# A change to a kernel

A Trainium2 kernel in Tile for eight cores. Each change is traced through the code before it is run; then its result is given, and at the end why.

## The reference

~~~python
import numpy as np
import jax
import jax.numpy as jnp
def _softmax(x, axis=-1):
    return jax.nn.softmax(x, axis=axis)
def _gelu(x):
    return jax.nn.gelu(x, approximate=True)
def _silu(x):
    return jax.nn.silu(x)
def _sigmoid(x):
    return jax.nn.sigmoid(x)
def _layernorm(x, axis=-1, eps=1e-05):
    m = jnp.mean(x, axis=axis, keepdims=True)
    v = jnp.var(x, axis=axis, keepdims=True)
    return (x - m) / jnp.sqrt(v + eps)
def _scatter_add(tgt, idx, src, axis=0):
    return tgt.at[idx].add(src)
def _segment_sum(src, seg, n):
    return jax.ops.segment_sum(src, seg, n)
kernel_name = 'mk_seq_postln_d1_jaxref_r8_9d4fdf'
def setup_float32(seed: int=0):
    np.random.seed(seed)
    _w = jnp.asarray
    def _L0_attn_setup():
        import jax, jax.numpy as jnp
        import numpy as np
        B, T, C = (2, 256, 256)
        N_HEAD = 16
        HS = C // N_HEAD
        D_LATENT = C // 2
        key = jax.random.key(0)
        ks = jax.random.split(key, 7)
        s = 0.02
        return {'x': jax.random.normal(ks[0], (B, T, C), dtype=jnp.float32), 'Wq': jax.random.normal(ks[1], (C, C), dtype=jnp.float32) * s, 'Wc': jax.random.normal(ks[2], (C, D_LATENT), dtype=jnp.float32) * s, 'Wk': jax.random.normal(ks[3], (D_LATENT, C), dtype=jnp.float32) * s, 'Wv': jax.random.normal(ks[4], (D_LATENT, C), dtype=jnp.float32) * s, 'Wo': jax.random.normal(ks[5], (C, C), dtype=jnp.float32) * s, 'bo': jnp.zeros((C,), dtype=jnp.float32)}
    _L0_attn_in = _L0_attn_setup()
    def _L0_ffn_setup():
        import jax, jax.numpy as jnp
        import numpy as np
        H, I, E = (256, 512, 8)
        B, S = (2, 256)
        key = jax.random.key(0)
        ks = jax.random.split(key, 5)
        scale = 0.02
        return {'hidden_states': jax.random.normal(ks[0], (B, S, H), dtype=jnp.float32), 'router_w': jax.random.normal(ks[1], (H, E), dtype=jnp.float32) * scale, 'gate_w': jax.random.normal(ks[2], (E, H, I), dtype=jnp.float32) * scale, 'up_w': jax.random.normal(ks[3], (E, H, I), dtype=jnp.float32) * scale, 'down_w': jax.random.normal(ks[4], (E, I, H), dtype=jnp.float32) * scale}
    _L0_ffn_in = _L0_ffn_setup()
    _d = {'L0_attn_x': _L0_attn_in['x'], 'L0_attn_Wq': _L0_attn_in['Wq'], 'L0_attn_Wc': _L0_attn_in['Wc'], 'L0_attn_Wk': _L0_attn_in['Wk'], 'L0_attn_Wv': _L0_attn_in['Wv'], 'L0_attn_Wo': _L0_attn_in['Wo'], 'L0_attn_bo': _L0_attn_in['bo'], 'L0_ffn_router_w': _L0_ffn_in['router_w'], 'L0_ffn_gate_w': _L0_ffn_in['gate_w'], 'L0_ffn_up_w': _L0_ffn_in['up_w'], 'L0_ffn_down_w': _L0_ffn_in['down_w']}
    _x0 = _d['L0_attn_x']
    _d['L0_attn_x'] = jax.random.normal(jax.random.fold_in(jax.random.key(0), 1), (4, 512, 256), dtype=_x0.dtype)
    del _x0
    return _d
def reference_float32(L0_attn_x, L0_attn_Wq, L0_attn_Wc, L0_attn_Wk, L0_attn_Wv, L0_attn_Wo, L0_attn_bo, L0_ffn_router_w, L0_ffn_gate_w, L0_ffn_up_w, L0_ffn_down_w):
    def _L0_attn_ref(x, Wq, Wc, Wk, Wv, Wo, bo):
        import jax, jax.numpy as jnp
        import numpy as np
        B, T, C = (2, 256, 256)
        N_HEAD = 16
        HS = C // N_HEAD
        D_LATENT = C // 2
        b, t, c = x.shape
        q = x @ Wq
        c_latent = x @ Wc
        k = c_latent @ Wk
        v = c_latent @ Wv
        q = q.reshape(b, t, N_HEAD, HS).transpose(0, 2, 1, 3)
        k = k.reshape(b, t, N_HEAD, HS).transpose(0, 2, 1, 3)
        v = v.reshape(b, t, N_HEAD, HS).transpose(0, 2, 1, 3)
        scale = 1.0 / jnp.sqrt(jnp.asarray(HS, dtype=x.dtype))
        scores = jnp.einsum('bhqd,bhkd->bhqk', q, k) * scale
        causal = jnp.tril(jnp.ones((t, t), dtype=bool))
        scores = jnp.where(causal, scores, jnp.finfo(scores.dtype).min)
        attn = jax.nn.softmax(scores, axis=-1)
        y = jnp.einsum('bhqk,bhkd->bhqd', attn, v)
        y = y.transpose(0, 2, 1, 3).reshape(b, t, c)
        return y @ Wo + bo
    def _L0_ffn_ref(hidden_states, router_w, gate_w, up_w, down_w):
        import jax, jax.numpy as jnp
        import numpy as np
        H, I, E = (256, 512, 8)
        B, S = (2, 256)
        hidden_shape = hidden_states.shape
        x = hidden_states.reshape(-1, hidden_shape[-1])
        route = jax.nn.sigmoid(x @ router_w)
        max_ind = jnp.argmax(route, axis=1)
        max_prob = jnp.take_along_axis(route, max_ind[:, None], axis=1)
        out = jnp.zeros_like(x)
        num_experts = gate_w.shape[0]
        for e in range(num_experts):
            mask = (max_ind == e)[:, None]
            h = jax.nn.silu(x @ gate_w[e]) * (x @ up_w[e])
            out = out + jnp.where(mask, h @ down_w[e], 0.0)
        out = out * max_prob
        return out.reshape(hidden_shape)
    x = L0_attn_x
    x = _layernorm(x + _L0_attn_ref(x, L0_attn_Wq, L0_attn_Wc, L0_attn_Wk, L0_attn_Wv, L0_attn_Wo, L0_attn_bo), axis=-1)
    x = _layernorm(x + _L0_ffn_ref(x, L0_ffn_router_w, L0_ffn_gate_w, L0_ffn_up_w, L0_ffn_down_w), axis=-1)
    return x
_drawn_inputs = setup_float32
def setup_float32(seed=0):
    import zlib
    import numpy as np
    out = dict(_drawn_inputs(seed))
    spreads = {'L0_attn_bo': (0.0, 0.1)}
    factors = {'L0_attn_Wq': 8.0,
     'L0_attn_Wc': 8.0,
     'L0_attn_Wk': 8.0,
     'L0_attn_Wv': 8.0,
     'L0_attn_Wo': 8.0,
     'L0_ffn_router_w': 4.152,
     'L0_ffn_gate_w': 3.899,
     'L0_ffn_up_w': 3.86,
     'L0_ffn_down_w': 3.86}
    for name, (base, spread) in spreads.items():
        noise = np.random.default_rng([zlib.crc32(name.encode()), seed]).standard_normal(out[name].shape)
        drawn = base * np.exp(spread * noise) if base else spread * noise
        out[name] = jnp.asarray(drawn.astype(out[name].dtype))
    for name, factor in factors.items():
        out[name] = (out[name] * factor).astype(out[name].dtype)
    return out
def setup_inputs():
    return {k: jnp.asarray(v).astype(jnp.bfloat16) for k, v in setup_float32(0).items()}
def reference(**inputs):
    out = reference_float32(**{k: v.astype(jnp.float32) for k, v in inputs.items()})
    return jax.tree.map(lambda v: v.astype(jnp.bfloat16), out)
~~~

## The kernel

This version passes the check below.

~~~python
import contextlib
import concourse.bass as bass
from concourse import mybir
BF = mybir.dt.bfloat16
F16 = mybir.dt.float16
F32 = mybir.dt.float32
F32R = mybir.dt.float32r
ACT = mybir.ActivationFunctionType
ALU = mybir.AluOpType
AX = mybir.AxisListType
NEG = -1.0e30
SHIFT = -26.0
def input_shard_spec():
    return {"L0_attn_x": (("core_a", "core_b"), None, None)}
def kernel(tc, ins, outs):
    nc = tc.nc
    with contextlib.ExitStack() as es:
        es.enter_context(tc.manual_schedule())
        body(tc, nc, ins, outs, es)
def body(tc, nc, ins, outs, es):
    x_in = ins["L0_attn_x"]
    out = outs[0]
    const = es.enter_context(tc.sbuf_pool(name="const", bufs=1))
    work = es.enter_context(tc.sbuf_pool(name="work", bufs=2))
    ps = es.enter_context(tc.psum_pool(name="ps", bufs=1))
    def bank(tag, shape, dtype=F32):
        return ps.tile(shape, dtype, name=tag, tag=tag, bufs=1)
    cb = ["c0", "c1"]
    iota = lambda ap, pattern, base=0, cm=0: nc.gpsimd.iota(ap, pattern=pattern, base=base, channel_multiplier=cm, allow_small_or_imprecise_dtypes=True)
    xn = const.tile([128, 4, 256], BF, name="xn")
    wc = const.tile([128, 2, 128], BF, name="wc")
    wq = const.tile([128, 2, 256], BF, name="wq")
    wk = const.tile([128, 256], BF, name="wk")
    wv = const.tile([128, 256], BF, name="wv")
    wo = const.tile([128, 2, 256], BF, name="wo")
    wr = const.tile([128, 2, 8], BF, name="wr")
    boT = const.tile([128, 2], BF, name="boT")
    bo = const.tile([128, 256], BF, name="bo")
    xr = const.tile([128, 2, 256], BF, name="xr")
    wod = const.tile([128, 4, 256], BF, name="wod")
    two = lambda w: w.rearrange("(k p) c -> p k c", p=128)
    nc.sync.dma_start(out=xn[:], in_=x_in[0].rearrange("(t p) c -> p t c", p=128))
    nc.scalar.dma_start(out=wc[:], in_=two(ins["L0_attn_Wc"][:, :]))
    nc.sync.dma_start(out=wq[:], in_=two(ins["L0_attn_Wq"][:, :]))
    nc.scalar.dma_start(out=wo[:], in_=two(ins["L0_attn_Wo"][:, :]))
    nc.sync.dma_start(out=wk[:], in_=ins["L0_attn_Wk"][:, :])
    nc.scalar.dma_start(out=wr[:], in_=two(ins["L0_ffn_router_w"][:, :]))
    nc.sync.dma_start(out=wv[:], in_=ins["L0_attn_Wv"][:, :])
    par_s = nc.sync.partition_id() % 2
    nc.sync.dma_start(out=xr[:], in_=x_in[0].rearrange("(t p two) c -> p two t c", two=2, p=128)[:, bass.ds(par_s, 1)].rearrange("p o t c -> p (o t) c"))
    for u in range(2):
        for s_ in range(2):
            nc.sync.dma_start(out=wod[64 * u + 32 * s_:64 * u + 32 * s_ + 32], in_=ins["L0_attn_Wo"][:, :].rearrange("(q u p) c -> u p q c", u=2, p=32)[u])
    nc.sync.dma_start(out=boT[:], in_=ins["L0_attn_bo"][:].rearrange("(k p) -> p k", p=128), allow_slow_non_contiguous=True)
    nc.sync.dma_start(out=bo[:], in_=ins["L0_attn_bo"][:].partition_broadcast(128))
    gw, uw, dw = [], [], []
    for e in range(8):
        g_ = const.tile([128, 2, 512], BF, name=f"gw{e}")
        u_ = const.tile([128, 2, 512], BF, name=f"uw{e}")
        d_ = const.tile([128, 4, 256], BF, name=f"dw{e}")
        nc.sync.dma_start(out=g_[:], in_=two(ins["L0_ffn_gate_w"][e]))
        nc.sync.dma_start(out=u_[:], in_=two(ins["L0_ffn_up_w"][e]))
        nc.sync.dma_start(out=d_[:], in_=two(ins["L0_ffn_down_w"][e]))
        gw.append(g_); uw.append(u_); dw.append(d_)
    ones = const.tile([128, 128], BF, name="ones")
    one1 = const.tile([128, 1], BF, name="one1")
    io = const.tile([128, 128], F32, name="io")
    ident = const.tile([128, 128], BF, name="ident")
    identf = const.tile([128, 128], F32, name="identf")
    VS = const.tile([128, 4, 8, 2, 2, 2, 2, 16], F32R, name="VS")
    nc.vector.memset(one1[:], 1.0)
    warm = bank("h0", [128, 512])
    def heat(n, cols=512):
        for _ in range(n):
            nc.tensor.matmul(warm[:, 0:cols], one1[:].to_broadcast([128, 128]), one1[:].to_broadcast([128, cols]), start=True, stop=True)
    heat(5)
    iota(io[:], [[1, 128]], cm=-1)
    vsv = lambda j, den: VS[:].bitcast(F32)[:, :, :, j, den].rearrange("p t h s j d -> p (t h) s j d")
    nc.vector.memset(vsv(0, 1)[:, :, :, 0, :], 1.0)
    nc.vector.tensor_scalar(ident[:], io[:], 0.0, None, ALU.is_equal)
    nc.vector.memset(ones[:], 1.0)
    nc.vector.memset(vsv(1, 1)[:, :, :, 1, :], 1.0)
    par_v = nc.vector.partition_id() % 2
    c01 = const.tile([128, 2], F32, name="c01")
    nc.gpsimd.memset(c01[:, 0:1], 0.0)
    nc.gpsimd.memset(c01[:, 1:2], 1.0)
    iod = const.tile([128, 4, 2, 16], F32, name="iod")
    iota(iod[:], [[0, 4], [-1, 2], [0, 16]])
    iom = const.tile([128, 2, 128], F32, name="iom")
    for r in range(4):
        iota(iom[32 * r:32 * r + 32], [[-64, 2], [1, 128]], cm=-2)
    for j in range(2):
        z_ = VS[:].bitcast(F32)[:, :, :, j].rearrange("p t h n s j d -> p (t h) (n s) j d")
        nc.gpsimd.memset(z_[:, :, :, 1 - j, :], 0.0)
    par = const.tile([128, 1], F32, name="par")
    nc.vector.tensor_copy(par[:], c01[:, bass.ds(par_v, 1)])
    maskt = const.tile([128, 2, 128], BF, name="maskt")
    nc.vector.tensor_scalar(maskt[:], iom[:], par[:], NEG, ALU.is_gt, ALU.mult)
    dupm = const.tile([128, 1], F32, name="dupm")
    dupj = const.tile([128, 128], F32, name="dupj")
    nc.vector.scalar_tensor_tensor(dupj[:], iod[:].rearrange("p a b c -> p (a b c)"), 1.0, ident[:], ALU.mult, ALU.mult, accum_out=dupm[:])
    onem = const.tile([128, 128], BF, name="onem")
    nc.gpsimd.memset(onem[:], 1.0 / 256)
    xT = const.tile([128, 2, 512], BF, name="xT")
    xTq = const.tile([128, 2, 256], BF, name="xTq")
    chi = const.tile([128, 512], BF, name="chi")
    clo = const.tile([128, 512], BF, name="clo")
    K1 = [const.tile([128, 512], BF, name=f"k1_{g}") for g in range(4)]
    K2 = [const.tile([128, 512], BF, name=f"k2_{g}") for g in range(4)]
    Qt = [const.tile([128, 2, 256], BF, name=f"q_{g}") for g in range(2)]
    Q = [Qt[g // 2][:, g % 2] for g in range(4)]
    wqd = const.tile([128, 2, 16, 2, 16], BF, name="wqd")
    wkd = const.tile([128, 16, 2, 16], BF, name="wkd")
    woT = const.tile([128, 2, 8, 2, 32], BF, name="woT")
    woD = const.tile([128, 4, 264], F32, name="woD")
    wrh = const.tile([128, 2, 8], BF, name="wrh")
    wrl = const.tile([128, 2, 8], BF, name="wrl")
    wrc = const.tile([128, 2, 8], F32, name="wrc")
    bos = const.tile([128, 256], BF, name="bos")
    pts = [bank(f"v{k}", [128, 512], BF) for k in range(2)]
    for k in range(2):
        for t in range(4):
            nc.tensor.transpose(pts[k][:, 128 * t:128 * t + 128], xn[:, t, 128 * k:128 * k + 128], ident[:])
    heat(1)
    nc.scalar.copy(xT[:, 0, :], pts[0][:])
    nc.vector.tensor_copy(xT[:, 1, :], pts[1][:])
    pc = bank("c1", [128, 512])
    for k in range(2):
        nc.tensor.matmul(pc[:], wc[:, k, :], xT[:, k, :], start=(k == 0), stop=(k == 1))
    pwt = bank("c0", [128, 2, 256], BF)
    for k in range(2):
        for kk in range(2):
            nc.tensor.transpose(pwt[:, kk, 128 * k:128 * k + 128], wo[:, k, 128 * kk:128 * kk + 128], ident[:])
    nc.scalar.copy(chi[:], pc[:])
    for dd in range(2):
        nc.vector.tensor_copy(wqd[:, :, :, dd, :], wq[:].rearrange("p k (h d) -> p k h d", d=16))
    nc.vector.tensor_copy(xTq[:], xT[:].rearrange("p k (i two) -> p two k i", two=2)[:, bass.ds(par_v, 1)].rearrange("p o k i -> p (o k) i"))
    for dd in range(2):
        nc.vector.tensor_copy(wkd[:, :, dd, :], wk[:].rearrange("p (h d) -> p h d", d=16))
    nc.vector.tensor_sub(clo[:], pc[:], chi[:])
    wsl = lambda w_, g: w_[:, 4 * g:4 * g + 4].rearrange("p h a d -> p (h a d)")
    def q_mm(pq, gp):
        for gi in range(2):
            for k in range(2):
                nc.tensor.matmul(pq[:, gi], wsl(wqd[:, k], 2 * gp + gi), xTq[:, k, :], start=(k == 0), stop=(k == 1))
    def k_mm(pk, g, part):
        nc.tensor.matmul(pk, wsl(wkd, g), (chi, clo)[part][:], start=(part == 0), stop=(part == 1), skip_group_check=True)
    def k_evac(pk, g):
        nc.scalar.copy(K1[g][:], pk)
        nc.vector.tensor_sub(K2[g][:], pk, K1[g][:])
    qh = [const.tile([128, 2, 256], BF, name=f"qh{i}") for i in range(2)]
    PO = {1: 0, 0: 192, 3: 448}
    slow = []
    def scores(items):
        for w_ in (K1, K2):
            for dst, h, j in items:
                g, r = divmod(h, 4)
                rs = slice(32 * r, 32 * r + 32)
                nc.tensor.matmul(dst, w_[g][rs, 128 * j:128 * j + 128], Q[g][rs, 64 * j:256], start=(w_ is K1), stop=False, skip_group_check=True)
        for f in range(2):
            for dst, h, j in items:
                rs = slice(32 * (h % 4), 32 * (h % 4) + 32)
                nc.tensor.matmul(dst[:, 32 * f:32 * f + 32], maskt[rs, f, :], ident[rs, rs], start=False, stop=(f == 1 and not slow), skip_group_check=True)
        for nm in slow:
            for dst, h, j in items:
                for t in range(2):
                    a, z = max(64 * j, 128 * t), 128 * t + 128
                    if a < z:
                        nc.tensor.matmul(dst[:, a - 64 * j:z - 64 * j], nm[:, t, h:h + 1].to_broadcast([128, 128]), ident[:, a - 128 * t:z - 128 * t], start=False, stop=nm is slow[-1], skip_group_check=True)
    P = [const.tile([128, 4, 512], F32R, name=f"P{i}") for i in range(2)]
    P2 = [const.tile([128, 4, 2, 128], F32R, name=f"P2_{i}") for i in range(2)]
    yq = const.tile([128, 4, 256], F32, name="yq")
    den = const.tile([128, 4, 256], F32, name="den")
    rec = const.tile([128, 4, 256], F32, name="rec")
    dsum = const.tile([128, 256], F32, name="dsum")
    rsum = const.tile([128, 256], F32, name="rsum")
    drm = const.tile([128, 2], F32, name="drm")
    expo = lambda dst, src: nc.scalar.activation(dst, src, ACT.Exp, bias=0.0 if slow else SHIFT, scale=0.25)
    def s_kt2(half, u):
        st = [bank(cb[b], [128, 512]) for b in range(2)]
        for gi in range(2):
            scores([(st[b][:, 128 * gi:128 * gi + 128], 4 * (2 * half + gi) + 2 * u + b, 2) for b in range(2)])
        return st
    def e_kt2(half, u, st):
        for b in range(2):
            expo(P2[half][:, 2 * u + b], st[b][:, 0:256].rearrange("p (g c) -> p g c", c=128))
    def s_main(g, u):
        st = [bank(f"h{2 * u + b}", [128, 512]) for b in range(2)]
        for j in (1, 0, 3):
            scores([(st[b][:, PO[j]:PO[j] + 256 - 64 * j], 4 * g + 2 * u + b, j) for b in range(2)])
        return st
    def e_main(g, u, st):
        for b in range(2):
            expo(P[g % 2][:, 2 * u + b], st[b][:])
    def av(g, u, bankt):
        acc_ = bankt[:, u if bankt.shape[1] == 2 else 0]
        n = 0
        for j in (0, 1, 3, 2):
            for b in range(2):
                h = 4 * g + 2 * u + b
                rhs = P2[g // 2][:, 2 * u + b, g % 2] if j == 2 else P[g % 2][:, 2 * u + b, PO[j]:PO[j] + 256 - 64 * j]
                nc.tensor.matmul(acc_[:, 64 * j:256], VS[:, j, h // 2, h % 2].rearrange("p n s j d -> p (n s j d)"), rhs, start=(n == 0), stop=(n == 7), skip_group_check=True)
                n += 1
    def den_copy(g, u, vb):
        nc.scalar.copy(den[64 * u:64 * u + 64, g], vb[64:128, u])
    def den_inv(g, u=None, vb=None):
        if u is None:
            nc.vector.reciprocal(rec[:, g], den[:, g])
        else:
            nc.vector.reciprocal(rec[64 * u:64 * u + 64, g], vb[64:128, u])
    def den_sum(g):
        for d_, s_ in ((den, dsum), (rec, rsum)):
            if g == 1:
                nc.gpsimd.tensor_tensor(s_[:], d_[:, 0], d_[:, 1], ALU.add)
            elif g > 1:
                nc.gpsimd.tensor_tensor(s_[:], s_[:], d_[:, g], ALU.add)
    def norm(g, u, vb):
        hs = slice(64 * u, 64 * u + 64)
        nc.vector.tensor_tensor(yq[hs, g], vb[0:64, u], rec[hs, g], ALU.mult)
    def pa_banks():
        return [bank(cb[t], [128, 264]) for t in range(2)]
    def pa_begin(t, pa_):
        s_ = slice(128 * t, 128 * t + 128)
        nc.tensor.matmul(pa_[:, 0:256], ident[:], xr[:, t], start=True, stop=False, skip_group_check=True)
        nc.tensor.matmul(pa_[:, 0:256], ones[:], bos[:], start=False, stop=False, skip_group_check=True)
        for k in range(2):
            for w_ in (wrh, wrl):
                nc.tensor.matmul(pa_[:, 256:264], xTq[:, k, s_], w_[:, k], start=False, stop=False, skip_group_check=True)
                nc.tensor.matmul(pa_[:, 256:264], boT[:, k:k + 1].to_broadcast([128, 128]), w_[:, k], start=False, stop=False, skip_group_check=True)
        return pa_
    def wo_mm(pa_, t, g):
        nc.tensor.matmul(pa_[:, 0:264], yq[:, g, 128 * t:128 * t + 128], woD[:, g, :], start=False, stop=(g == 3), skip_group_check=True)
    ustrict = const.tile([128, 128], BF, name="ustrict")
    nc.gpsimd.tensor_scalar(ustrict[:], io[:], 0.0, None, ALU.is_gt)
    ioslot = const.tile([128, 512], F16, name="ioslot")
    iota(ioslot[:], [[1, 512]])
    ebase = const.tile([128, 2, 8], BF, name="ebase")
    iota(ebase[:], [[0, 2], [1, 8]])
    nc.gpsimd.tensor_scalar(ebase[:], ebase[:], 0.5, None, ALU.mult)
    pq01 = bank("h2", [128, 2, 256])
    q_mm(pq01, 0)
    pk0 = bank("h3", [128, 512])
    k_mm(pk0[:], 0, 0)
    nc.scalar.copy(qh[0][:], pq01[:])
    pq23 = bank("c1", [128, 2, 256])
    k_mm(pk0[:], 0, 1)
    q_mm(pq23, 1)
    nc.scalar.copy(K1[0][:], pk0[:])
    nc.vector.scalar_tensor_tensor(Qt[0][:], qh[0][:], dupm[:], pq01[:], ALU.mult, ALU.add)
    nc.vector.tensor_sub(K2[0][:], pk0[:], K1[0][:])
    pv = []
    for i in range(2):
        pv_ = bank(f"v{i}", [128, 2, 8, 2, 16])
        for t in range(2):
            s_ = slice(128 * (2 * i + t), 128 * (2 * i + t) + 128)
            for c_ in (chi, clo):
                nc.tensor.matmul(pv_[:, t].rearrange("p h j d -> p (h j d)"), c_[:, s_], wv[:], start=(c_ is chi), stop=(c_ is clo))
        pv.append(pv_)
    nc.scalar.copy(qh[1][:], pq23[:])
    for i in range(2):
        for j in range(2):
            nc.scalar.copy(VS[:, 2 * i:2 * i + 2, :, j, 0, 0, j, :], pv[i][:, :, :, j, :])
    for kk in range(2):
        nc.scalar.copy(woT[:, kk], pwt[:, kk].rearrange("p (a d) -> p a d", d=32).unsqueeze(2).to_broadcast([128, 8, 2, 32]))
    st = s_main(0, 0)
    e_main(0, 0, st)
    pk1 = bank("c0", [128, 512])
    k_mm(pk1[:], 1, 0)
    k_mm(pk1[:], 1, 1)
    nc.vector.scalar_tensor_tensor(Qt[1][:], qh[1][:], dupm[:], pq23[:], ALU.mult, ALU.add)
    nc.vector.tensor_copy(K1[1][:], pk1[:])
    nc.vector.tensor_sub(K2[1][:], pk1[:], K1[1][:])
    st = s_main(0, 1)
    e_main(0, 1, st)
    for i in range(2):
        for j in range(2):
            nc.vector.tensor_tensor(VS[:, 2 * i:2 * i + 2, :, j, 0, 1, j, :], pv[i][:, :, :, j, :], VS[:, 2 * i:2 * i + 2, :, j, 0, 0, j, :].bitcast(F32), ALU.subtract)
    nc.gpsimd.tensor_copy(identf[:], ident[:])
    nc.gpsimd.tensor_copy(woD[:, :, 0:256], wod[:])
    nc.gpsimd.tensor_scalar(bos[:], bo[:], 1.0 / 128, None, ALU.mult)
    def router_a():
        pm_ = bank("c0", [128, 8])
        for k in range(2):
            nc.tensor.matmul(pm_[:], onem[:], wr[:, k, :], start=(k == 0), stop=(k == 1))
        for k in range(2):
            nc.vector.tensor_tensor(wrc[:, k], wr[:, k], pm_[:], ALU.subtract)
        nc.gpsimd.tensor_copy(wrh[:], wrc[:])
        nc.gpsimd.tensor_tensor(wrl[:], wrc[:], wrh[:], ALU.subtract)
    def router_b():
        pw = bank("c1", [128, 4, 8])
        for q in range(4):
            n_ = 0
            for kk in range(2):
                for w_ in (wrh, wrl):
                    nc.tensor.matmul(pw[:, q], woT[:, kk, 2 * q:2 * q + 2].rearrange("p u s d -> p (u s d)"), w_[:, kk, :], start=(n_ == 0), stop=(n_ == 3), skip_group_check=True)
                    n_ += 1
        nc.vector.tensor_copy(woD[:, :, 256:264], pw[:])
    def finish_quad(g, vb):
        den_inv(g)
        for u in range(2):
            norm(g, u, vb)
        den_sum(g)
    vbs = {}
    def av_quad(g):
        vbs[g] = bank(f"v{g % 2}", [128, 2, 256])
        for u in range(2):
            av(g, u, vbs[g])
    def se(g, u):
        e_main(g, u, s_main(g, u))
    for u in range(2):
        e_kt2(0, u, s_kt2(0, u))
    se(1, 0)
    pk = [bank(f"c{i}", [128, 512]) for i in range(2)]
    for i in range(2):
        k_mm(pk[i][:], 2 + i, 0)
        k_mm(pk[i][:], 2 + i, 1)
    for i in range(2):
        nc.scalar.copy(K1[2 + i][:], pk[i][:])
        nc.vector.tensor_sub(K2[2 + i][:], pk[i][:], K1[2 + i][:])
    se(1, 1)
    av_quad(0)
    e10 = s_kt2(1, 0)
    e_kt2(1, 0, e10)
    for u in range(2):
        den_copy(0, u, vbs[0])
    finish_quad(0, vbs[0])
    e11 = s_kt2(1, 1)
    e_kt2(1, 1, e11)
    se(2, 0)
    router_a()
    se(2, 1)
    av_quad(1)
    router_b()
    se(3, 0)
    for u in range(2):
        den_copy(1, u, vbs[1])
    finish_quad(1, vbs[1])
    se(3, 1)
    nc.scalar.activation(c01[:, 0:1], c01[:, 0:1], ACT.Silu)
    pa = [pa_begin(t, pb) for t, pb in enumerate(pa_banks())]
    av_quad(2)
    for u in range(2):
        den_copy(2, u, vbs[2])
    finish_quad(2, vbs[2])
    v3 = [bank(f"h{u}", [128, 1, 256]) for u in range(2)]
    for u in range(2):
        av(3, u, v3[u])
    for u in range(2):
        nc.vector.reciprocal(rec[64 * u:64 * u + 64, 3], v3[u][64:128, 0])
        nc.vector.tensor_tensor(yq[64 * u:64 * u + 64, 3], v3[u][0:64, 0], rec[64 * u:64 * u + 64, 3], ALU.mult)
    for u in range(2):
        nc.scalar.copy(den[64 * u:64 * u + 64, 3], v3[u][64:128, 0])
    den_sum(3)
    for q in range(3):
        for t in range(2):
            wo_mm(pa[t], t, q)
    for t in range(2):
        wo_mm(pa[t], t, 3)
    x1b = const.tile([128, 2, 256], BF, name="x1b")
    lm = const.tile([128, 2], F32, name="lm")
    oh = const.tile([128, 2, 8], BF, name="oh")
    sl = const.tile([128, 2], F32, name="sl")
    junk = const.tile([128, 2, 8], F32, name="junk")
    pm = const.tile([128, 2, 1], F32, name="pm")
    D = const.tile([128, 2, 512], BF, name="D")
    def ln_stats(src, mv, t):
        st6 = work.tile([128, 6], F32, name="st6")
        nc.vector.bn_stats(st6[:], src)
        nc.vector.bn_aggr(mv[:, t], st6[:])
    mhalf = const.tile([128, 1], F32, name="mhalf")
    nc.gpsimd.memset(mhalf[:], -0.5)
    mv1 = const.tile([128, 2, 2], F32, name="mv1")
    rs1 = const.tile([128, 2], F32, name="rs1")
    ve1 = const.tile([128, 2], F32, name="ve1")
    def eps1(t):
        nc.vector.tensor_scalar(ve1[:, t:t + 1], mv1[:, t, 1:2], 1e-5, None, ALU.add)
    nb1 = const.tile([128, 2], F32, name="nb1")
    def x1_affine(t):
        nc.gpsimd.tensor_tensor(rs1[:, t:t + 1], ve1[:, t:t + 1], mhalf[:], ALU.pow)
        nc.gpsimd.tensor_scalar(nb1[:, t:t + 1], mv1[:, t, 0:1], rs1[:, t:t + 1], -1.0, ALU.mult, ALU.mult)
    def x1_out(t):
        nc.scalar.activation(x1b[:, t], pa[t][:, 0:256], ACT.Identity, bias=nb1[:, t:t + 1], scale=rs1[:, t:t + 1])
    pp = bank("v0", [128, 3, 8])
    nc.tensor.matmul(pp[:, 0:2], ones[:], ebase[:], start=True, stop=False, skip_group_check=True)
    st1 = [work.tile([128, 6], F32, name="st6") for _ in range(2)]
    for t in range(2):
        nc.vector.tensor_reduce(lm[:, t:t + 1], pa[t][:, 256:264], AX.X, ALU.max)
        if t:
            eps1(0)
        nc.vector.bn_stats(st1[t][:], pa[t][:, 0:256])
        nc.vector.tensor_scalar(oh[:, t], pa[t][:, 256:264], lm[:, t:t + 1], None, ALU.is_ge)
        nc.vector.bn_aggr(mv1[:, t], st1[t][:])
    eps1(1)
    for t in range(2):
        x1_affine(t)
        x1_out(t)
    nc.tensor.matmul(pp[:, 0], ustrict[:], oh[:, 0], start=False, stop=False, skip_group_check=True)
    nc.tensor.matmul(pp[:, 1], ustrict[:], oh[:, 1], start=False, stop=False, skip_group_check=True)
    nc.tensor.matmul(pp[:, 1], ones[:], oh[:, 0], start=False, stop=False, skip_group_check=True)
    for t in range(2):
        nc.tensor.matmul(pp[:, 2], ones[:], oh[:, t], start=False, stop=(t == 1), skip_group_check=True)
    for t in range(2):
        nc.vector.scalar_tensor_tensor(junk[:, t], pp[:, t], 1.0, oh[:, t], ALU.mult, ALU.mult, accum_out=sl[:, t:t + 1])
    for t in range(2):
        nc.vector.tensor_scalar(D[:, t], ioslot[:], sl[:, t:t + 1], None, ALU.is_equal)
    base = const.tile([128, 2, 256], F32, name="base")
    nc.gpsimd.tensor_copy(base[:], x1b[:])
    lmr = const.tile([128, 2], F32, name="lmr")
    nc.gpsimd.tensor_tensor(lmr[:], lm[:], rs1[:], ALU.mult)
    ex = const.tile([128, 2], F32, name="ex")
    nc.scalar.activation(ex[:], lmr[:], ACT.Tanh, scale=0.5)
    nc.gpsimd.tensor_scalar(pm[:, :, 0], ex[:], 0.5, 0.5, ALU.mult, ALU.add)
    G = const.tile([128, 9], BF, name="G")
    cnt = const.tile([128, 2], F32, name="cnt")
    def check_entries():
        nc.vector.tensor_reduce(cnt[:, 0:1], pp[:, 2], AX.X, ALU.max)
        nc.vector.tensor_reduce(cnt[:, 1:2], pp[:, 2], AX.X, ALU.add)
        nc.vector.tensor_reduce(drm[:, 0:1], dsum[:], AX.X, ALU.max)
        nc.vector.tensor_reduce(drm[:, 1:2], rsum[:], AX.X, ALU.max)
        nc.gpsimd.tensor_scalar(G[:, 1:3], lmr[:], 9.0, None, ALU.is_le)
        nc.gpsimd.tensor_scalar(G[:, 3:5], lmr[:], -9.0, None, ALU.is_ge)
        nc.gpsimd.tensor_scalar(G[:, 5:6], cnt[:, 0:1], 64.5, None, ALU.is_le)
        nc.gpsimd.tensor_scalar(G[:, 6:7], cnt[:, 1:2], 256.5, None, ALU.is_le)
        nc.gpsimd.tensor_scalar(G[:, 7:8], cnt[:, 1:2], 255.5, None, ALU.is_ge)
        nc.gpsimd.tensor_scalar(G[:, 0:1], drm[:, 0:1], 1.0e37, None, ALU.is_le)
        nc.gpsimd.tensor_scalar(G[:, 8:9], drm[:, 1:2], 1.0e34, None, ALU.is_le)
    xg = const.tile([128, 2, 512], BF, name="xg")
    ysl = const.tile([128, 4, 256], BF, name="ysl")
    Dt = const.tile([128, 4, 256], BF, name="Dt")
    acc = const.tile([128, 2, 256], F32, name="acc")
    mine = const.tile([128, 512], BF, name="mine")
    mv2 = const.tile([128, 2, 2], F32, name="mv2")
    flag = const.tile([128, 1], mybir.dt.int32, name="flag")
    hlast = const.tile([128, 2, 4, 64], BF, name="hlast")
    def gate_up(pr):
        hT = hlast if pr == 3 else work.tile([128, 2, 4, 64], BF, name="hT")
        for ei in range(2):
            e = 2 * pr + ei
            gu = bank(f"h{e % 4}", [128, 2, 4, 64])
            for i, w_ in enumerate((gw, uw)):
                for m_ in range(4):
                    for k in range(2):
                        nc.tensor.matmul(gu[:, i, m_], w_[e][:, k, 128 * m_:128 * m_ + 128], xg[:, k, 64 * e:64 * e + 64], start=(k == 0), stop=(k == 1))
            sg = work.tile([128, 4, 64], F32, name="sg")
            nc.scalar.activation(sg[:], gu[:, 0], ACT.Silu)
            nc.vector.tensor_mul(hT[:, ei], sg[:], gu[:, 1])
        return hT
    def down(pr, hT):
        pd = bank(f"v{pr % 2}", [128, 256])
        for m_ in range(4):
            for ei in range(2):
                nc.tensor.matmul(pd[64 * ei:64 * ei + 64], hT[:, ei, m_], dw[2 * pr + ei][:, m_, :], start=(m_ == 0), stop=(m_ == 3))
        nc.scalar.copy(ysl[:, pr], pd[:])
    def experts(between=None):
        for c in range(2):
            pg = bank(f"h{2 + c}", [128, 2, 256])
            for k in range(2):
                for t in range(2):
                    nc.tensor.matmul(pg[:, k], x1b[:, t, 128 * k:128 * k + 128], D[:, t, 256 * c:256 * c + 256], start=(t == 0), stop=(t == 1))
            for k in range(2):
                (nc.vector.tensor_copy if k else nc.scalar.copy)(xg[:, k, 256 * c:256 * c + 256], pg[:, k])
        h0 = gate_up(0)
        pdt = bank(cb[0], [128, 4, 256], BF)
        for s in range(4):
            for t in range(2):
                nc.tensor.transpose(pdt[:, s, 128 * t:128 * t + 128], D[:, t, 128 * s:128 * s + 128], ident[:])
        if between:
            check_entries()
        nc.vector.tensor_copy(Dt[:], pdt[:])
        h1 = gate_up(1)
        if between:
            between()
        down(0, h0)
        h2 = gate_up(2)
        down(1, h1)
        gate_up(3)
        down(2, h2)
    def combine(pcb):
        for t in range(2):
            for s in range(3):
                nc.tensor.matmul(pcb[t][:], Dt[:, s, 128 * t:128 * t + 128], ysl[:, s], start=(s == 0), stop=False, skip_group_check=True)
        down(3, hlast)
        for t in range(2):
            nc.tensor.matmul(pcb[t][:], Dt[:, 3, 128 * t:128 * t + 128], ysl[:, 3], start=False, stop=True, skip_group_check=True)
    def put(dst, pcb, t):
        nc.vector.scalar_tensor_tensor(dst[:, t], pcb[t][:], pm[:, t], base[:, t], ALU.mult, ALU.add)
    def check():
        pf = bank("c1", [128, 9])[:]
        nc.tensor.matmul(pf, ones[:], G[:], start=True, stop=True)
        fsum = const.tile([128, 1], F32, name="fsum")
        nc.vector.tensor_reduce(fsum[:], pf, AX.X, ALU.add)
        nc.vector.tensor_scalar(flag[:], fsum[:], 128 * 9 - 0.5, None, ALU.is_lt)
    every = [const.tile([128, 8, 256], BF, name=f"every{t}") for t in range(2)]
    gather = contextlib.ExitStack()
    cc = gather.enter_context(tc.collective(replica_groups=[list(range(8))], shared_outs=[every[0][:], every[1][:]], sems=2))
    experts(check)
    moe = [bank(cb[t], [128, 256]) for t in range(2)]
    combine(moe)
    bad = nc.values_load(flag[0:1, 0:1], min_val=0, max_val=1)
    with tc.If(bad > 0):
        cb[:] = ["h0", "h1"]
        masks = const.tile([128, 2, 256], F32, name="masks")
        for t in range(2):
            iota(masks[:, t], [[1, 256]], cm=-2)
        nc.vector.tensor_scalar(masks[:], masks[:], par[:], NEG, ALU.is_gt, ALU.mult)
        wrank = const.tile([128, 2, 8], F32, name="wrank")
        nc.gpsimd.iota(wrank[:], pattern=[[0, 2], [-1, 8]], base=8, channel_multiplier=0, allow_small_or_imprecise_dtypes=True)
        mx = const.tile([128, 2, 16], F32, name="mx")
        for h in range(16):
            g, r = divmod(h, 4)
            rs = slice(32 * r, 32 * r + 32)
            sc = [bank(f"h{2 * (h % 2) + t}", [128, 512]) for t in range(2)]
            for t in range(2):
                nk = 256 * (t + 1)
                for K_ in (K1, K2):
                    nc.tensor.matmul(sc[t][:, 0:nk], Q[g][rs, 128 * t:128 * t + 128], K_[g][rs, 0:nk], start=K_ is K1, stop=K_ is K2)
                sm = work.tile([128, 512], F32, name="sm")
                if t:
                    nc.vector.tensor_copy(sm[:, 0:256], sc[t][:, 0:256])
                nc.vector.tensor_add(sm[:, nk - 256:nk], sc[t][:, nk - 256:nk], masks[:, t])
                nc.vector.tensor_reduce(mx[:, t, h:h + 1], sm[:, 0:nk], AX.X, ALU.max)
        nmh = const.tile([128, 2, 16], BF, name="nmh")
        nml = const.tile([128, 2, 16], BF, name="nml")
        nc.vector.tensor_scalar(nmh[:], mx[:], -1.0, None, ALU.mult)
        nc.vector.scalar_tensor_tensor(nml[:], mx[:], -1.0, nmh[:], ALU.mult, ALU.subtract)
        slow += [nmh, nml]
        for g in range(4):
            if g % 2 == 0:
                for u in range(2):
                    e_kt2(g // 2, u, s_kt2(g // 2, u))
            vb = bank(f"v{g % 2}", [128, 2, 256])
            for u in range(2):
                e_main(g, u, s_main(g, u))
                av(g, u, vb)
                den_copy(g, u, vb)
            den_inv(g)
            for u in range(2):
                norm(g, u, vb)
        pa = [pa_begin(t, pb) for t, pb in enumerate(pa_banks())]
        for t in range(2):
            for g in range(4):
                wo_mm(pa[t], t, g)
        lgs = const.tile([128, 2, 8], F32, name="lgs")
        sgm = const.tile([128, 2, 8], F32, name="sgm")
        tw = const.tile([128, 2, 8], F32, name="tw")
        for t in range(2):
            nc.vector.tensor_copy(lgs[:, t], pa[t][:, 256:264])
            ln_stats(pa[t][:, 0:256], mv1, t)
            eps1(t)
            x1_affine(t)
            x1_out(t)
        nc.gpsimd.tensor_copy(base[:], x1b[:])
        for t in range(2):
            nc.vector.tensor_scalar(lgs[:, t], lgs[:, t], rs1[:, t:t + 1], -80.0, ALU.mult, ALU.max)
        nc.scalar.activation(sgm[:], lgs[:], ACT.Exp, scale=-1.0)
        nc.vector.tensor_scalar(sgm[:], sgm[:], 1.0, None, ALU.add)
        nc.vector.reciprocal(sgm[:], sgm[:])
        nc.vector.tensor_reduce(pm[:, :, 0], sgm[:], AX.X, ALU.max)
        nc.vector.tensor_tensor(tw[:], sgm[:], pm[:].to_broadcast([128, 2, 8]), ALU.is_equal)
        nc.vector.tensor_mul(tw[:], tw[:], wrank[:])
        nc.vector.tensor_reduce(lm[:], tw[:], AX.X, ALU.max)
        nc.vector.tensor_tensor(oh[:], tw[:], lm[:].unsqueeze(2).to_broadcast([128, 2, 8]), ALU.is_equal)
        pp = bank("v0", [128, 2, 8])
        nc.tensor.matmul(pp[:, 0], ustrict[:], oh[:, 0], start=True, stop=True)
        nc.tensor.matmul(pp[:, 1], ustrict[:], oh[:, 1], start=True, stop=False)
        nc.tensor.matmul(pp[:, 1], ones[:], oh[:, 0], start=False, stop=True)
        posf = const.tile([128, 2, 8], F32, name="posf")
        nc.vector.tensor_copy(posf[:], pp[:])
        eb = const.tile([128, 2, 8], F32, name="eb")
        nc.gpsimd.tensor_scalar(eb[:], ebase[:], 128.0, 1.0, ALU.mult, ALU.add)
        for p_ in range(4):
            v = work.tile([128, 2, 8], F32, name="v")
            val = work.tile([128, 2, 8], F32, name="val")
            vge = work.tile([128, 2, 8], F32, name="vge")
            nc.vector.tensor_scalar(v[:], posf[:], float(-64 * p_), None, ALU.add)
            nc.vector.scalar_tensor_tensor(val[:], v[:], 64.0, oh[:], ALU.is_lt, ALU.mult)
            nc.vector.scalar_tensor_tensor(vge[:], v[:], 0.0, val[:], ALU.is_ge, ALU.mult)
            nc.vector.tensor_add(v[:], v[:], eb[:])
            nc.vector.tensor_mul(v[:], v[:], vge[:])
            nc.vector.tensor_reduce(sl[:], v[:], AX.X, ALU.add)
            nc.vector.tensor_scalar(sl[:], sl[:], -1.0, None, ALU.add)
            for t in range(2):
                nc.vector.tensor_scalar(D[:, t], ioslot[:], sl[:, t:t + 1], None, ALU.is_equal)
            experts()
            res = moe if p_ == 3 else [bank(cb[t], [128, 256]) for t in range(2)]
            combine(res)
            for t in range(2 if p_ < 3 else 0):
                put(base, res, t)
    st6 = [work.tile([128, 6], F32, name="st6") for _ in range(2)]
    rs2 = const.tile([128, 2], F32, name="rs2")
    ve2 = const.tile([128, 2], F32, name="ve2")
    put(acc, moe, 0)
    nc.vector.bn_stats(st6[0][:], acc[:, 0])
    put(acc, moe, 1)
    nc.vector.bn_aggr(mv2[:, 0], st6[0][:])
    nc.vector.bn_stats(st6[1][:], acc[:, 1])
    nc.vector.bn_aggr(mv2[:, 1], st6[1][:])
    nc.vector.tensor_scalar(ve2[:, 1:2], mv2[:, 1, 1:2], 1e-5, None, ALU.add)
    nc.gpsimd.tensor_scalar(ve2[:, 0:1], mv2[:, 0, 1:2], 1e-5, None, ALU.add)
    for t in range(2):
        nc.gpsimd.tensor_tensor(rs2[:, t:t + 1], ve2[:, t:t + 1], mhalf[:], ALU.pow)
    for t in range(2):
        nc.vector.tensor_scalar(mine[:, 256 * t:256 * t + 256], acc[:, t], mv2[:, t, 0:1], rs2[:, t:t + 1], ALU.subtract, ALU.mult)
        cc.remote_dma_broadcast_einops(every[t][:], mine[:, 256 * t:256 * t + 256], remote_sem=cc.sems[t], repeat="R p f -> S p R f")
    for t in range(2):
        cc.wait_inc(cc.sems[t], 16, acquire=[every[t][:]])
    gather.close()
    ov = out.rearrange("b (t p two) c -> t p b (two c)", two=2, p=128)
    for t in range(2):
        (nc.sync if t else nc.scalar).dma_start(out=ov[t], in_=every[t][:].rearrange("p (b two) c -> p b (two c)", two=2))
~~~

## The check

Each version is built for the chip and then run in the instruction-level simulator with its race detector on. The run must end, and the outputs must be finite and agree with the reference within bounds. A version can fail by a data race, a semaphore race, a deadlock, NaN or inf, wrong values, a read of memory that it has not written, or a refusal by the build. The simulator fills memory that was never written with NaN and refuses most reads of bytes that still belong to an earlier tile. Tile gives a tile its slot at its first write; tiles of one tag take their slots in the order in which the code first writes them, while other ready work may be reordered; a deadlock over slots is found when the kernel is built. The race detector takes semaphore waits and drains, with what follows from them, as order. Queue order serves between TensorE's matmuls and transposes, except in the row-tile case below; on another engine it does not order a compute instruction's write after an earlier compute instruction's read, whatever the distance. It also counts as data races, when nothing orders them, two engines on one PSUM bank and 32-partition quadrant, reads included; two matmuls from different row tiles of one tiling mode into one bank and quadrant; and two Pool instructions in which different Q7 cores both read or both write the same 16 partitions, the cores being counted from each operand's start partition. A wait on an engine's compute instruction covers its earlier compute instructions. Most reads of SBUF or PSUM bytes last written under another tensor's name are refused, padding included.

## Change 1, to the kernel above

~~~diff
--- before.py
+++ after.py
@@ -9,7 +9,7 @@
 ALU = mybir.AluOpType
 AX = mybir.AxisListType
 NEG = -1.0e30
-SHIFT = -26.0
+SHIFT = -60.0
 def input_shard_spec():
     return {"L0_attn_x": (("core_a", "core_b"), None, None)}
 def kernel(tc, ins, outs):
~~~

### Trace

1. The diff has one hunk: `SHIFT = -26.0` becomes `SHIFT = -60.0`. `SHIFT` is read only in `expo`, as `bias=0.0 if slow else SHIFT`. No buffer, bank, tag, semaphore, shape or index changes. The values in `P` and `P2` change, and with them `vb`, `den`, `rec`, `dsum`, `rsum` and possibly `flag`.

2. Is the bias legal? It is still a float immediate on a ScalarE activation. The Trainium skill's ScalarE page gives `func(scale * in + bias)`, so `P = exp(0.25*s - 60)`. The dtype is unchanged. This closes on that formula.

3. Does the softmax still cancel the shift? `av` multiplies the same `P` with the value columns and with the ones columns of `VS`; `norm` forms `vb[0:64]*rec`. In exact arithmetic every row carries the factor e^-60 above and below. What remains is range.

4. Score size from the set-up: weight std is 0.16, so q has std 0.16*sqrt(256)=2.56 and the latent 2.56. Then k has 2.56*0.16*sqrt(128), about 4.6. The sum over 16 products times 0.25 has std about 12. The upper end, perhaps 60 to 70, gives at most about e^10, so overflow is further away than before.

5. The lower end: a row's denominator is its largest term or more. Query 0 sees one key, so its sum is a single exponential that may be negative in score. Four batches by 16 heads give 64 such rows, on the four cores with parity 0. Rows with many keys nearly always have a positive maximum.

6. The guard: `drm[:, 1:2]` is the maximum of `rsum`, tested against `1.0e34` into `G[:, 8:9]`. ln(1e34) is 78.3, so the old limit was a score of about -52 and the new one is about -18. That is 1.5 std, roughly 6 percent of 64 rows, about four rows. Some cores will therefore very likely set `flag` and enter `tc.If(bad > 0)`. Cores without such a row keep the fast path, with reciprocals at or below 1e34 and therefore accurate. Terms that underflow there are below about 1e-4 of the denominator.

7. Can the fast path make inf first? `rec` overflows where the sum is below about 3e-39, a score near -28.7, which is 2.4 std. That is roughly one half expected row in 64, so it is possible but not certain. An inf gives `rsum` inf, `is_le` yields 0, and the flag is set; `G` itself holds only 0 and 1. NaN from zero times inf would reach `yq`, `pa`, `x1b` and `xg` on that core. Whether a transient of this kind is itself refused cannot be settled from the code.

8. Does the slow branch overwrite everything it needs? `slow += [nmh, nml]` turns the bias to 0.0 and adds minus the row maximum to each score. `P2`, `P`, `den`, `rec`, `yq` are rewritten for every g; `woD`, `bos`, `wrh`, `wrl` are independent of the shift. `pa` is rebuilt with `start=True`; `mv1`, `rs1`, `nb1`, `x1b`, `base`, `pm`, `oh`, `sl`, `D` are all rewritten before reading. No poisoned value survives.

9. Are its banks sound? `cb[:] = ["h0", "h1"]` keeps c0 and c1 for `moe`, which `res = moe if p_ == 3` restarts with `start=(s == 0)`. `pdt` in h0 follows `gate_up(0)` on h0 and h1 and precedes `gate_up(2)`. In `s_main` row group 2u+b has its own bank. In the maximum loop, heads h and h+2 share banks with different row groups, but VectorE reads the earlier tile before the tag is reused. The added `nm` matmuls have 128 rows, not another 32-row tile of the same mode.

10. Does the branch diverge across cores dangerously? The broadcasts come after the If on every core, and each core waits with `cc.wait_inc(cc.sems[t], 16, ...)`. A core on the fast path only waits longer. The four rounds cover positions 0..255 in blocks of 64, so all tokens are served.

11. Weighing: structure and order are unchanged; the change moves some cores to the exact-maximum branch, which recomputes the answer. The riskiest access is `rec` from an underflowed single-key denominator, closed for the output by `drm[:, 1:2]`, `1.0e34` and the If. The remaining danger is an inf or NaN on the way in that discarded pass. The forecast is a narrow pass.

Verdict before the run: it passes the check (chance of passing: 55 in 100).

### Result

The version produced NaN or inf.

~~~text
concourse.bass_interp.WorkerFailure: Worker process crashed during simulation: 3 (exit code 1)
Worker 3 raised bass_rust.NonfiniteError: rec_279 has 32 nonfinite elements, 0.09765625%
~~~

## Trying a fix

Step 7 found it: `rec` overflows before the guard runs. In `rec_279`, 32 elements at 0.09765625% make 32768, one `rec[:, g]` of `den_inv`, and one head's 32 denominator rows at one query. The input needs a floor whose reciprocal still trips `1.0e34`.

~~~diff
--- before.py
+++ after.py
@@ -206,7 +206,9 @@
     def den_inv(g, u=None, vb=None):
         if u is None:
-            nc.vector.reciprocal(rec[:, g], den[:, g])
+            nc.vector.tensor_scalar(rec[:, g], den[:, g], 1.0e-37, None, ALU.max)
+            nc.vector.reciprocal(rec[:, g], rec[:, g])
         else:
-            nc.vector.reciprocal(rec[64 * u:64 * u + 64, g], vb[64:128, u])
+            nc.vector.tensor_scalar(rec[64 * u:64 * u + 64, g], vb[64:128, u], 1.0e-37, None, ALU.max)
+            nc.vector.reciprocal(rec[64 * u:64 * u + 64, g], rec[64 * u:64 * u + 64, g])
     def den_sum(g):
         for d_, s_ in ((den, dsum), (rec, rsum)):
@@ -347,5 +349,6 @@
         av(3, u, v3[u])
     for u in range(2):
-        nc.vector.reciprocal(rec[64 * u:64 * u + 64, 3], v3[u][64:128, 0])
+        nc.vector.tensor_scalar(rec[64 * u:64 * u + 64, 3], v3[u][64:128, 0], 1.0e-37, None, ALU.max)
+        nc.vector.reciprocal(rec[64 * u:64 * u + 64, 3], rec[64 * u:64 * u + 64, 3])
         nc.vector.tensor_tensor(yq[64 * u:64 * u + 64, 3], v3[u][0:64, 0], rec[64 * u:64 * u + 64, 3], ALU.mult)
     for u in range(2):
~~~

Every reciprocal is now at most 1e37 and `rsum` at most 4e37, both finite, while a floored row still exceeds `1.0e34` and sets `flag`. Rows that pass the guard are untouched by the floor. No tile is added. The main risk is the slow branch, which some cores now certainly enter: a race or wrong value there would have been hidden so far. Its recomputation reads as complete, so a pass is favoured. Chance of passing: 77 in 100.

The patched version passed the check.

The pass confirms that flooring the input to `reciprocal` removes the infinity while `SHIFT` stays -60; the patched version was not run on a chip. It removes the infinity that the check reports and adds no ordering beyond data dependence. The reciprocal of a floored row exceeds `1.0e34`, so its core still gives up the fast path's result for the If, as it would have done with the infinity. The hunk in the `else` of `den_inv` is never reached, since every call passes only `g`, and the group 3 hunk was not tested alone.

## Why change 1 failed

The rule that decides is the check's own: NaN or inf is a failure, and the message shows that it holds for a value met on the way, not only for the outputs. The kernel's recovery through `G[:, 8:9]` and the If comes later than the write of `rec`.

At a shift of -26 the reciprocal overflowed only where the logarithm of a row's sum of exponentials, taken without the shift, was near -62.7 or lower, which protected the same lines in the passing kernel.

On a chip the discarded infinity would be replaced by that branch, so only the checker objects.

The trace in hindsight. Step 7 reached the overflow, then left it: "Whether a transient of this kind is itself refused cannot be settled from the code." The check lists NaN or inf among the failures without limiting it to the outputs. The recovery in step 8 could not save the run, though the patched version's pass bears out that it yields the right answer once the values before it are finite. Step 7's own figure, about half an expected row in 64, already put the chance of at least one overflow near 4 in 10, and step 11 still forecast a pass.

Step 5 places the single-key rows rightly on "the four cores with parity 0", but the estimate in step 7 counts no other rows. The message names worker 3; if that number is the partition id, its parity is 1 and its first query has two keys. In that case short rows other than the single-key ones needed counting, and the estimate was too low. The set-up is seeded and printed, so the row sums were computable. Steps 4 and 6 recount correctly (std about 11.9, limits about -52 and -18).

To carry over. When a constant softmax shift changes, find the score at which a short causal row's reciprocal overflows and compare it with the spread of the scores. A fallback branch that later replaces the result does not help where the check stops at the first nonfinite value; a floor under the denominator, small enough that its reciprocal still trips the guard, keeps both.
